# A change to a kernel

A Trainium2 kernel in Tile for eight cores. Each change is traced through the code before it is run; then its result is given, and at the end why.

## The inputs

From the reference program:

~~~python
kernel_name = 'mk_decoder_preln_d1_seqx_r2_84d666'
~~~

The reference program's inputs, by name, type and shape, before any split over the cores:

~~~text
x: bfloat16 [16, 100, 512]
ctx_1024: bfloat16 [16, 722, 512]
L0_attn_WQ: bfloat16 [512, 2048]
L0_attn_bQ: bfloat16 [2048]
L0_attn_WK: bfloat16 [512, 512]
L0_attn_bK: bfloat16 [512]
L0_attn_WV: bfloat16 [512, 2048]
L0_attn_bV: bfloat16 [2048]
L0_attn_WO: bfloat16 [512, 512]
L0_attn_bO: bfloat16 [512]
L0_attn_sink_scalars: bfloat16 [64]
L0_attn_v_nulls: bfloat16 [64, 32]
L0_xattn_Wq: bfloat16 [512, 512]
L0_xattn_bq: bfloat16 [512]
L0_xattn_Wk: bfloat16 [512, 512]
L0_xattn_bk: bfloat16 [512]
L0_xattn_Wv: bfloat16 [512, 512]
L0_xattn_bv: bfloat16 [512]
L0_xattn_Wo: bfloat16 [512, 512]
L0_xattn_bo: bfloat16 [512]
L0_ffn_w_freq_real: bfloat16 [512, 512]
L0_ffn_w_freq_imag: bfloat16 [512, 512]
L0_ffn_bias: bfloat16 [512]
~~~

## The kernel

This version passes the check below. Parts that the changes do not touch are left out, as marked.

~~~python
import numpy as np
import ml_dtypes
import concourse.bass as bass
from concourse import mybir
F32 = mybir.dt.float32
BF = mybir.dt.bfloat16
ALU = mybir.AluOpType
ACTF = mybir.ActivationFunctionType
AX = mybir.AxisListType
T = 100
KV = 722
HK = 361
NB = 2
BIG = float(2**40)
NEG = -30000.0
SCALE = float(1.0 / np.sqrt(np.float32(32.0)))
def input_shard_spec():
    ax = ("core_a", "core_b", "hbm")
    return {"x": (ax, None, None), "ctx_1024": (ax, None, None)}
def _tables():
    bf = ml_dtypes.bfloat16
    t = {}
# ... lines 23 to 31 left out
    eye = np.eye(128, dtype=np.float32)
    t["pa"] = np.concatenate([eye, -eye, rm, bones, np.cos(ang), np.sin(ang)], 1).astype(np.float32).astype(bf)
    q = np.arange(T)[:, None]
    k = np.arange(T)[None, :]
    dist = q - k
    masks = np.stack([(dist >= g) & (dist < h) for h, g in [(16, 0), (128, 16), (128, 0)]], 0)
    mb = np.where(masks, 0.0, NEG)
    zb = np.where((~masks).any(-1), 0.0, NEG)
    t["pb"] = np.concatenate(
        [
            mb.transpose(1, 0, 2).reshape(T, 300),
            masks.astype(np.float32).transpose(2, 0, 1).reshape(T, 300),
            (~masks).astype(np.float32).transpose(2, 0, 1).reshape(T, 300),
            np.repeat(zb.T[:, :, None], 16, 2).reshape(T, 48),
        ],
        1,
    ).astype(np.float32).astype(bf)
    sel = np.zeros((33, 10, T), np.float32)
    for r, row in enumerate((0, 1, 2, 3, 4, 32, 5, 6, 7, 8)):
        sel[row, r, :] = 4.0 if r == 3 else 1.0
    t["sel"] = sel.astype(bf)
    ne = np.zeros((65, 48, 101), np.float32)
    for h in range(48):
        ne[h % 16, h, :] = -1.0
    t["negE"] = ne.astype(bf)
    n = np.arange(512)
    w = 2 * np.pi * ((n[:, None] * n[None, :]) % 512) / 512.0
    co, si = np.cos(w), np.sin(w)
    def cut(ms, width):
        a = np.stack([m.reshape(4, 128, 512 // width, width) for m in ms], 0)
        return a.transpose(3, 2, 1, 0, 4).reshape(512 // width, 128, -1).astype(np.float32).astype(bf)
    t["fq"] = cut([co, si, -co], 128)
    t["fm"] = cut([co, si], 256)
    return t
def kernel(tc, ins, outs):
# ... lines 67 to 69 left out
    with (
        tc.sbuf_pool(name="const", bufs=1) as cp,
        tc.sbuf_pool(name="work", bufs=2) as wp,
        tc.sbuf_pool(name="topk", bufs=3) as kp,
        tc.psum_pool(name="ps", bufs=1) as pp,
    ):
        lane = {"mode": 0, "n": 0}
        def b1(shape, dtype=F32, name="b1", tag="bx"):
            if lane["mode"] == 0:
                tag = ("b1", "bx")[lane["n"] % 2]
                lane["n"] += 1
            full = pp.tile([128, 512] if dtype == F32 else [128, 1024], dtype, name=name, tag=tag, bufs=2)
            n = int(np.prod(shape[1:]))
            v = full[0 : shape[0], 0:n]
            if len(shape) == 3:
                v = v.rearrange("p (a b) -> p a b", a=shape[1])
            elif len(shape) == 4:
                v = v.rearrange("p (a b c) -> p a b c", a=shape[1], b=shape[2])
            return v
        def b2(name, tag):
            return pp.tile([128, 2, 512], F32, name=name, tag=tag, bufs=1)
        blk = tc.block(schedule_with_timeline_sim=True)
        blk.__enter__()
        nc.scalar.preload_act_table_set("natural_log_exp_and_others")
        pid = nc.sync.partition_id()
        x_sb = cp.tile([T, NB, 512], BF, name="x_sb")
        nc.sync.dma_start(out=x_sb[:, 0, :], in_=ins["x"][0])
        def load_const(k, eng):
            a = dram[k]
            tl = cp.tile(list(a.shape), BF, name="c_" + k)
            eng.dma_start(out=tl[:], in_=a[:])
            return tl
        def load_w(name, c0, c1, tag, eng, slot=None):
            tl = cp.tile([128, 4, c1 - c0], BF, name=tag, tag=slot or tag)
            eng.dma_start(out=tl[:], in_=ins[name][:, c0:c1].rearrange("(c p) o -> p c o", p=128))
            return tl
        def tload_w(name, tag):
            tl = cp.tile([128, 4, 512], BF, name=tag)
            nc.sync.dma_start_transpose(out=tl[:], in_=ins[name][:, :])
            return tl
        brow = cp.tile([65, 512], BF, name="brow")
        nc.vector.memset(brow[:], 0.0)
        sel = cp.tile([65, 10, T], BF, name="c_sel")
        nc.vector.memset(sel[32:64], 0.0)
        nc.vector.memset(sel[64:65], 0.0)
        negE = cp.tile([65, 48, 101], BF, name="c_negE")
        def brows(r0, name, nr, eng):
            eng.dma_start(out=brow[r0 : r0 + nr, :], in_=ins[name][0 : nr * 512].rearrange("(r o) -> r o", r=nr))
        pa = load_const("pa", nc.sync)
        nc.sync.dma_start(out=sel[0:33], in_=dram["sel"][:])
        brows(8, "L0_attn_bK", 1, nc.sync)
        brows(5, "L0_attn_bQ", 3, nc.sync)
        nc.sync.dma_start(out=x_sb[:, 1, :], in_=ins["x"][1])
        ident, nident, rot, bones = (pa[:, i * 128 : (i + 1) * 128] for i in range(4))
        cosT = pa[:, 512 : 512 + T]
        sinT = pa[:, 512 + T : 512 + 2 * T]
        wk = load_w("L0_attn_WK", 0, 512, "wk", nc.sync)
        wq = [load_w("L0_attn_WQ", 0, 512, "wq0", nc.sync)]
        pb = load_const("pb", nc.sync)
        wv = [load_w("L0_attn_WV", 0, 512, "wv0", nc.sync)]
        nc.sync.dma_start(out=negE[:], in_=dram["negE"][:])
        for i in (1, 2):
            wq.append(load_w("L0_attn_WQ", i * 512, (i + 1) * 512, f"wq{i}", nc.sync))
            wv.append(load_w("L0_attn_WV", i * 512, (i + 1) * 512, f"wv{i}", nc.sync))
        maskb = pb[:, 0:300].rearrange("p (a k) -> p a k", a=3)
        maskT = pb[:, 300:600].rearrange("p (a k) -> p a k", a=3)
        nmaskT = pb[:, 600:900].rearrange("p (a k) -> p a k", a=3)
        zb = pb[:, 900:948]
        brows(3, "L0_attn_bO", 1, nc.scalar)
        brows(4, "L0_ffn_bias", 1, nc.scalar)
        rowt = cp.tile([36, 128], BF, name="rowt")
        def rows(r0, name, n0, n1):
            nr = (n1 - n0) // 128
            nc.gpsimd.dma_start(
                out=rowt[r0 : r0 + nr, :], in_=ins[name][n0:n1].rearrange("(r p) -> r p", p=128)
            )
        va = [cp.tile([101, 48, 33], BF, name=f"va{b}") for b in range(NB)]
        nc.gpsimd.memset(va[0][:, :, 32:33], 1.0)
        sinkrow = cp.tile([65, 48], BF, name="sinkrow")
        nc.gpsimd.dma_start(out=sinkrow[64:65, :], in_=ins["L0_attn_sink_scalars"][0:48][None, :])
        sinkb = cp.tile([T, 48], BF, name="sinkb")
        nc.gpsimd.dma_start(out=sinkb[:], in_=ins["L0_attn_sink_scalars"][0:48].partition_broadcast(T))
        kz = [[cp.tile([128, 4, T], BF, name=f"kz{b}{j}") for j in range(4)] for b in range(NB)]
        for j in range(4):
            nc.gpsimd.memset(kz[0][j][:], 0.0)
        vn = cp.tile([1, 48, 32], BF, name="vn", tag="vx00")
        bvr = cp.tile([1, 48, 32], BF, name="bvr", tag="vx01")
# ... lines 157 to 169 left out
        nc.gpsimd.dma_start(
            out=rowt[20:24, :].rearrange("r (j d) -> r j d", d=32),
            in_=ins["L0_attn_sink_scalars"][48:64].rearrange("(r j) -> r j", j=4)[:, :, None].to_broadcast([4, 4, 32]),
        )
        ctxT = [cp.tile([128, 4, 736], BF, name=f"ctxT{b}") for b in range(NB)]
        xwkT = tload_w("L0_xattn_Wk", "xwkT")
        nc.sync.dma_start_transpose(out=ctxT[0][:, :, 0:720], in_=ins["ctx_1024"][0][0:720, :])
        xwqT = tload_w("L0_xattn_Wq", "xwqT")
        wv.append(load_w("L0_attn_WV", 1536, 2048, "wv3", nc.sync))
        wo = load_w("L0_attn_WO", 0, 512, "wo", nc.sync)
        xwvT = tload_w("L0_xattn_Wv", "xwvT")
        nc.sync.dma_start_transpose(out=ctxT[1][:, :, 0:720], in_=ins["ctx_1024"][1][0:720, :])
        xwoT = tload_w("L0_xattn_Wo", "xwoT")
        ctail = cp.tile([2, NB, 512], BF, name="ctail")
        nc.gpsimd.dma_start(out=ctail[:], in_=ins["ctx_1024"][:, 720:722, :].rearrange("b k c -> k b c"))
        xbo = cp.tile([33, 512], BF, name="xbo")
        nc.gpsimd.dma_start(out=xbo[32:33, :], in_=ins["L0_xattn_bo"][:][None, :])
        nc.gpsimd.dma_start(out=va[1][100:101, :, 0:32], in_=vn[:])
        for j in range(4):
            nc.gpsimd.memset(kz[1][j][:], 0.0)
        nc.gpsimd.memset(va[1][:, :, 32:33], 1.0)
        pcol = cp.tile([128, 36], F32, name="pcol")
        bqs = cp.tile([128, 4], F32, name="bqs")
        zt = cp.tile([T, 48], F32, name="zt")
        c3a = cp.tile([128, 4], F32, name="c3a")
        o3c = cp.tile([128, 4], F32, name="o3c")
        def do_tanh(dst, src, tmp):
            nc.scalar.activation(out=tmp, in_=src, func=ACTF.Exp, scale=2.0)
            nc.vector.tensor_scalar(out=tmp, in0=tmp, scalar1=1.0, scalar2=None, op0=ALU.add)
            nc.vector.reciprocal(tmp, tmp)
            nc.vector.tensor_scalar(out=dst, in0=tmp, scalar1=-2.0, scalar2=1.0, op0=ALU.mult, op1=ALU.add)
        def prep_sinks():
            th1 = cp.tile([T, 48], F32, name="th1")
            do_tanh(zt[:], sinkb[:], th1[:])
            nc.vector.tensor_tensor(out=zt[:], in0=zt[:], in1=zb, op=ALU.max)
            th2 = cp.tile([65, 48], F32, name="th2")
            do_tanh(negE[64:65, :, 100], sinkrow[64:65, :], th2[64:65, :])
        def prep_cols():
            pt = b1([128, 36], BF, "pcol_ps")
            nc.tensor.transpose(pt, rowt[:], ident[0:36, 0:36])
            nc.vector.tensor_copy(out=pcol[:], in_=pt)
            nc.vector.tensor_scalar(out=bqs[:], in0=pcol[:, 0:4], scalar1=SCALE, scalar2=None, op0=ALU.mult)
            ts3 = cp.tile([128, 4], F32, name="ts3")
            th3 = cp.tile([128, 4], F32, name="th3")
            do_tanh(ts3[:], pcol[:, 20:24], th3[:])
            mx3 = cp.tile([128, 4], F32, name="mx3")
            nc.vector.tensor_scalar(out=mx3[:], in0=ts3[:], scalar1=0.0, scalar2=None, op0=ALU.max)
            nc.scalar.activation(out=c3a[:], in_=mx3[:], func=ACTF.Exp, scale=-1.0)
            c3b = cp.tile([128, 4], F32, name="c3b")
            nc.vector.tensor_sub(c3b[:], ts3[:], mx3[:])
            nc.scalar.activation(out=c3b[:], in_=c3b[:], func=ACTF.Exp)
            z3 = cp.tile([128, 4], F32, name="z3")
            nc.vector.scalar_tensor_tensor(out=z3[:], in0=c3a[:], scalar=float(T), in1=c3b[:], op0=ALU.mult, op1=ALU.add)
            nc.vector.reciprocal(z3[:], z3[:])
            nc.vector.tensor_mul(c3a[:], c3a[:], z3[:])
            nc.vector.tensor_mul(c3b[:], c3b[:], z3[:])
            nc.vector.scalar_tensor_tensor(out=o3c[:], in0=pcol[:, 12:16], scalar=float(T), in1=c3a[:], op0=ALU.mult, op1=ALU.mult)
            nc.vector.tensor_mul(c3b[:], c3b[:], pcol[:, 16:20])
            nc.vector.tensor_add(o3c[:], o3c[:], c3b[:])
            for br in range(3):
                nc.gpsimd.tensor_tensor(out=o3c[:], in0=o3c[:], in1=pcol[:, 24 + 4 * br : 28 + 4 * br], op=ALU.add)
        def layernorm(src, dst, nm):
            st = wp.tile([T, 6], F32, name="st" + nm, tag="lnst")
            mv = wp.tile([T, 2], F32, name="mv" + nm, tag="lnmv")
            rs = wp.tile([T, 1], F32, name="rs" + nm, tag="lnrs")
            nc.vector.bn_stats(out=st[:], in_=src)
            nc.vector.bn_aggr(out=mv[:], in_=st[:])
            nc.vector.tensor_scalar(out=rs[:], in0=mv[:, 1:2], scalar1=1e-5, scalar2=None, op0=ALU.add)
            nc.scalar.activation(out=rs[:], in_=rs[:], func=ACTF.Ln)
            nc.scalar.activation(out=rs[:], in_=rs[:], func=ACTF.Exp, scale=-0.5)
            nc.vector.tensor_scalar(
                out=dst, in0=src, scalar1=mv[:, 0:1], scalar2=rs[:, 0:1], op0=ALU.subtract, op1=ALU.mult
            )
        def transpose4(src, dst, nm):
            ps = b1([128, 4, T], BF, "tp" + nm)
            for c in range(4):
                nc.tensor.transpose(ps[:, c, :], src[:, c * 128 : (c + 1) * 128], ident[0:T, 0:T])
            nc.vector.tensor_copy(out=dst, in_=ps)
        epsq = cp.tile([128, 1], F32, name="epsq")
        nc.vector.memset(epsq[:], float(np.finfo(np.float32).eps))
        onec = cp.tile([128, 1], BF, name="onec")
        nc.vector.memset(onec[:], 1.0)
        xT = [cp.tile([128, 4, T], BF, name=f"xT{b}") for b in range(NB)]
        qh = [cp.tile([128, 12, T], BF, name=f"qh{b}") for b in range(NB)]
        mxT = [[cp.tile([65, T], BF, name=f"mxT{b}{r}") for r in range(3)] for b in range(NB)]
# ... lines 255 to 258 left out
        x1 = [cp.tile([T, 512], F32, name=f"x1_{b}") for b in range(NB)]
        xs = [cp.tile([128, 4], BF, name=f"xs{b}") for b in range(NB)]
        obs = [[None] * 3 for b in range(NB)]
        def xprep(b):
            xn = wp.tile([T, 512], BF, name="xn", tag="xn")
            layernorm(x_sb[:, b, :], xn[:], f"a{b}")
            transpose4(xn, xT[b][:], f"a{b}")
            ps = b1([128, 4], F32, "xsps")
            for c in range(4):
                nc.tensor.matmul(ps[:, c : c + 1], lhsT=xn[:, c * 128 : (c + 1) * 128], rhs=onec[0:T, :], start=True, stop=True)
            nc.vector.tensor_copy(out=xs[b][:], in_=ps)
            yield
        pend = {}
        def qk_a(b, w, row, un):
            ps = b1([128, 4, T], F32, "qkps")
            for g in range(4):
                for c in range(4):
                    nc.tensor.matmul(
                        ps[:, g, :], lhsT=w[:, c, g * 128 : (g + 1) * 128], rhs=xT[b][:, c, :], start=(c == 0), stop=False
                    )
                nc.tensor.matmul(
                    ps[:, g, :], lhsT=brow[:, g * 128 : (g + 1) * 128], rhs=sel[:, row, :], start=False, stop=True
                )
            a = wp.tile([128, 4, T], BF, name="qka", tag="qka", bufs=4)
            nc.scalar.copy(out=a[:], in_=ps)
            sq = wp.tile([128, 4, T], BF, name="qksq", tag="qksq", bufs=3)
            nc.scalar.activation(out=sq[:], in_=ps, func=ACTF.Square)
            pend[b, un] = (a, sq)
            yield
        def qk_b(b, un):
            a, sq = pend.pop((b, un))
            rt = b1([128, 4, T], F32, "rt")
            nc.tensor.matmul(rt, lhsT=rot, rhs=a[:], start=True, stop=True)
            ss = b1([128, 4, T], F32, "ss")
            nc.tensor.matmul(ss, lhsT=bones, rhs=sq[:], start=True, stop=True)
            rs = wp.tile([128, 4, T], F32, name="qkrs", tag="qkrs", bufs=2)
            if un is None:
                nc.scalar.activation(out=rs[:], in_=ss, func=ACTF.Ln)
            else:
                nc.scalar.activation(out=rs[:], in_=ss, func=ACTF.Ln, scale=1.0 / 32.0, bias=epsq[:, 0:1])
            rsb = wp.tile([128, 4, T], BF, name="qkrsb", tag="qkrsb", bufs=2)
            nc.scalar.activation(out=rsb[:], in_=rs[:], func=ACTF.Exp, scale=-0.5)
            c4 = cosT[:, None, :].to_broadcast([128, 4, T])
            s4 = sinT[:, None, :].to_broadcast([128, 4, T])
            t1 = wp.tile([128, 4, T], BF, name="qkt1", tag="qkt1", bufs=2)
            nc.vector.tensor_tensor(out=t1[:], in0=a[:], in1=c4, op=ALU.mult)
            t2 = wp.tile([128, 4, T], BF, name="qkt2", tag="qkt2", bufs=2)
            nc.vector.tensor_tensor(out=t2[:], in0=rt, in1=s4, op=ALU.mult)
            nc.vector.tensor_tensor(out=t1[:], in0=t1[:], in1=t2[:], op=ALU.add)
            if un is None:
                for j in range(4):
                    sl = slice(32 * j, 32 * j + 32)
                    eng = nc.vector
                    eng.tensor_tensor(out=kz[b][j][sl], in0=t1[sl], in1=rsb[sl], op=ALU.mult)
            else:
                nc.vector.tensor_tensor(out=qh[b][:, un : un + 4, :], in0=t1[:], in1=rsb[:], op=ALU.mult)
            yield
        def values(b, br):
            ps = b1([T, 512], F32, "vps")
            for c in range(4):
                nc.tensor.matmul(ps, lhsT=xT[b][:, c, :], rhs=wv[br][:, c, :], start=(c == 0), stop=(c == 3))
            nc.scalar.copy(
                out=va[b][0:T, br * 16 : (br + 1) * 16, 0:32], in_=ps.rearrange("p (h d) -> p h d", d=32)
            )
            yield
        o3 = [cp.tile([128, 4], F32, name=f"o3{b}") for b in range(NB)]
        def branch3(b):
            ps = b1([128, 4], F32, "v3ps")
            for g in range(4):
                for c in range(4):
                    nc.tensor.matmul(
                        ps[:, g : g + 1], lhsT=wv[3][:, c, g * 128 : (g + 1) * 128], rhs=xs[b][:, c : c + 1],
                        start=(c == 0), stop=(c == 3),
                    )
            nc.vector.tensor_tensor(out=o3[b][:], in0=ps, in1=c3a[:], op=ALU.mult)
            nc.vector.tensor_tensor(out=o3[b][:], in0=o3[b][:], in1=o3c[:], op=ALU.add)
            yield
        e0s = {}
        def attn_s(b, br, wide):
            mxa = wp.tile([T, 16], F32, name="mxa", tag="mxa", bufs=2)
            step = 2 if wide else 1
            for g0 in range(0, 4, step):
                if wide:
                    full = b2("sps", ("s1", "s2")[g0 // 2])
                    pss = [full[0:T, w, 0 : 4 * T].rearrange("p (j t) -> p j t", j=4) for w in range(2)]
                else:
                    pss = [b1([T, 4, T], F32, "sps")]
                for w, ps in enumerate(pss):
                    g = g0 + w
                    nc.tensor.matmul(
                        ps, lhsT=ident[0:T, 0:T], rhs=maskb[:, br : br + 1, :].to_broadcast([T, 4, T]),
                        start=True, stop=False,
                    )
                    for j in range(4):
                        nc.tensor.matmul(
                            ps[:, j, :], lhsT=qh[b][:, br * 4 + g, :], rhs=kz[b][j][:, g, :], start=False, stop=(j == 3)
                        )
                if wide:
                    nc.vector.tensor_reduce(
                        out=mxa[:, g0 * 4 : g0 * 4 + 8].rearrange("p (w j) -> p w j", w=2),
                        in_=full[0:T, :, 0 : 4 * T].rearrange("p w (j t) -> p w j t", j=4), axis=AX.X, op=ALU.max,
                    )
                else:
                    nc.vector.tensor_reduce(out=mxa[:, g0 * 4 : g0 * 4 + 4], in_=pss[0], axis=AX.X, op=ALU.max)
                yield
            mxb = wp.tile([T, 16], BF, name="mxb", tag="mxb")
            nc.vector.tensor_tensor(out=mxb[:], in0=mxa[:], in1=zt[:, br * 16 : br * 16 + 16], op=ALU.max)
            pst = b1([16, T], BF, "mxtps")
            nc.tensor.transpose(pst, mxb[:], ident[0:T, 0:T])
            nc.vector.tensor_copy(out=mxT[b][br][0:16, :], in_=pst)
            e0 = wp.tile([T, 16], F32, name="e0", tag="e0", bufs=4)
            nc.scalar.activation(out=e0[:], in_=mxb[:], func=ACTF.Exp, scale=-1.0)
            e0s[b, br] = e0
            yield
        def attn_o(b, br):
            e0 = e0s.pop((b, br))
            ob = wp.tile([T, 16, 32], BF, name=f"ob{br}", tag=f"ob{br}", bufs=2)
            obs[b][br] = ob
            pts = []
            def st(g):
                un = br * 4 + g
                ps = b1([101, 4, T], F32, "stps")
                for j in range(4):
                    nc.tensor.matmul(
                        ps[:, j, :], lhsT=negE[:, un * 4 + j, :], rhs=mxT[b][br][:], start=(j == 0), stop=False,
                        skip_group_check=True,
                    )
                for j in range(4):
                    nc.tensor.matmul(
                        ps[0:T, j, :], lhsT=kz[b][j][:, g, :], rhs=qh[b][:, un, :], start=False, stop=(j == 3),
                        skip_group_check=True,
                    )
                pt_ = wp.tile([101, 4, T], BF, name="pT", tag="pT", bufs=5)
                nc.scalar.activation(out=pt_[:], in_=ps, func=ACTF.Exp)
                (nc.vector if b == 0 or br == 2 else nc.gpsimd).tensor_tensor(
                    out=pt_[0:T], in0=pt_[0:T], in1=maskT[:, br : br + 1, :].to_broadcast([T, 4, T]), op=ALU.mult
                )
                pts.append(pt_)
            def u(hf):
                h0 = br * 16 + hf * 8
                ups = b1([T, 8, 33], F32, "ups")
                nc.tensor.matmul(ups, lhsT=nmaskT[:, br, :], rhs=va[b][0:T, h0 : h0 + 8, :], start=True, stop=True)
                eu = wp.tile([T, 8, 33], BF, name="eu", tag="eu", bufs=3)
                nc.vector.tensor_tensor(
                    out=eu[:], in0=ups, in1=e0[:, hf * 8 : hf * 8 + 8, None].to_broadcast([T, 8, 33]), op=ALU.mult
                )
                return eu
            def o(hf, eu):
                h0 = br * 16 + hf * 8
                ops = b1([T, 8, 33], F32, "ops")
                nc.tensor.matmul(ops, lhsT=ident[0:T, 0:T], rhs=eu[:], start=True, stop=False)
                for h in range(8):
                    nc.tensor.matmul(
                        ops[:, h, :], lhsT=pts[hf * 2 + h // 4][:, h % 4, :], rhs=va[b][:, h0 + h, :], start=False,
                        stop=(h == 7),
                    )
                rz = wp.tile([T, 8], F32, name="rz", tag="rz")
                nc.vector.reciprocal(rz[:], ops[:, :, 32])
                nc.vector.tensor_tensor(
                    out=ob[:, hf * 8 : hf * 8 + 8, :], in0=ops[:, :, 0:32],
                    in1=rz[:, :, None].to_broadcast([T, 8, 32]), op=ALU.mult,
                )
            eu0 = u(0)
            st(0)
            yield
            st(1)
            yield
            eu1 = u(1)
            st(2)
            yield
            o(0, eu0)
            st(3)
            yield
            o(1, eu1)
            yield
        def attn_end(b):
            ot = b1([128, 4, T], F32, "otps")
            for g in range(4):
                for br in range(3):
                    nc.tensor.matmul(
                        ot[:, g, :], lhsT=obs[b][br][:].rearrange("p h d -> p (h d)")[:, g * 128 : (g + 1) * 128],
                        rhs=ident[0:T, 0:T], start=(br == 0), stop=(br == 2),
                    )
            oT = wp.tile([128, 4, T], BF, name="oT", tag="oT")
            nc.vector.tensor_tensor(
                out=oT[:], in0=ot, in1=o3[b][:, :, None].to_broadcast([128, 4, T]), op=ALU.add
            )
            ps = b1([T, 512], F32, "wops")
            nc.tensor.matmul(ps, lhsT=sel[:, 3, :], rhs=brow[:], start=True, stop=False)
            for c in range(4):
                nc.tensor.matmul(ps, lhsT=oT[:, c, :], rhs=wo[:, c, :], start=False, stop=(c == 3))
            nc.vector.scalar_tensor_tensor(
                out=x1[b][:], in0=ps, scalar=0.25, in1=x_sb[:, b, :], op0=ALU.mult, op1=ALU.add
            )
            yield
        def self_attn(b, wide):
            yield from qk_a(b, wk, 9, None)
            yield from qk_a(b, wq[0], 6, 0)
            yield from qk_b(b, None)
            yield from qk_b(b, 0)
            yield from qk_a(b, wq[1], 7, 4)
            yield from values(b, 0)
            if b == 0:
                prep_sinks()
            yield from attn_s(b, 0, wide)
            yield from qk_b(b, 4)
            yield from qk_a(b, wq[2], 8, 8)
            yield from attn_s(b, 1, wide)
            yield from attn_o(b, 0)
            yield from qk_b(b, 8)
            yield from values(b, 1)
            yield from attn_s(b, 2, wide)
            yield from attn_o(b, 1)
            yield from values(b, 2)
            if b == 0:
                prep_cols()
            yield from branch3(b)
            yield from attn_o(b, 2)
            yield from attn_end(b)
        kT = [cp.tile([128, 4, KV], BF, name=f"kT{b}") for b in range(NB)]
        vx = [None, None]
        def ctx_tail(b):
            ps = b1([128, 4, 2], BF, "ctps")
            for c in range(4):
                nc.tensor.transpose(ps[:, c, :], ctail[0:2, b, c * 128 : (c + 1) * 128], ident[0:2, 0:2])
            nc.vector.tensor_copy(out=ctxT[b][:, :, 720:722], in_=ps)
        def ctx_k(b, g, tag):
            if tag is None:
                pss = [b1([128, HK], F32, "kps") for hf in range(2)]
            else:
                full = b2("kps", tag)
                pss = [full[:, hf, 0:HK] for hf in range(2)]
            for hf in range(2):
                for c in range(4):
                    nc.tensor.matmul(
                        pss[hf], lhsT=xwkT[:, c, g * 128 : (g + 1) * 128],
                        rhs=ctxT[b][:, c, hf * HK : (hf + 1) * HK], start=(c == 0), stop=(c == 3),
                    )
                if tag is None:
                    nc.scalar.activation(
                        out=kT[b][:, g, hf * HK : (hf + 1) * HK], in_=pss[hf], func=ACTF.Identity, bias=pcol[:, 4 + g : 5 + g]
                    )
            if tag is not None:
                nc.scalar.activation(
                    out=kT[b][:, g, :].rearrange("p (a k) -> p a k", a=2), in_=full[:, :, 0:HK], func=ACTF.Identity,
                    bias=pcol[:, 4 + g : 5 + g],
                )
        def ctx_v(b, m):
            n = min(128, KV - m * 128)
            if vx[b] is None:
                vx[b] = [cp.tile([128, 3, 512], BF, name="vx1", tag=(("vx00", "vx01"), ("wv1", "wv3"))[b][h]) for h in range(2)]
            ps = b1([n, 512], F32, "xvps")
            for c in range(4):
                nc.tensor.matmul(
                    ps, lhsT=ctxT[b][:, c, m * 128 : m * 128 + n], rhs=xwvT[:, c, :], start=(c == 0), stop=(c == 3)
                )
            nc.scalar.copy(out=vx[b][m // 3][0:n, m % 3, :], in_=ps)
        qz = [cp.tile([128, 4, 3, 4, 32], BF, name=f"qz{b}") for b in range(NB)]
        qr = cp.tile([128, 8 * 144], BF, name="qr")
        for b in range(NB):
            nc.gpsimd.memset(qz[b][:], 0.0)
        nc.gpsimd.memset(qr[:], 0.0)
        qrv = qr[:].rearrange("p (a n) -> p a n", n=144)
        def xq(b):
            xn = wp.tile([T, 512], BF, name="xn2", tag="xn")
            layernorm(x1[b][:], xn[:], f"b{b}")
            xnT = wp.tile([128, 4, T], BF, name="xnT", tag="xnT")
            transpose4(xn, xnT[:], f"b{b}")
            qt = wp.tile([128, 4, T], BF, name="qt", tag="qt", bufs=1)
            for g in range(4):
                ps = b1([128, T], F32, "xqps")
                for c in range(4):
                    nc.tensor.matmul(
                        ps, lhsT=xwqT[:, c, g * 128 : (g + 1) * 128], rhs=xnT[:, c, :], start=(c == 0), stop=(c == 3)
                    )
                if b == 0:
                    for j in range(4):
                        sl = slice(32 * j, 32 * j + 32)
                        src = ps[sl, 0:96].rearrange("p (i s) -> p i s", s=32)
                        if j % 2:
                            nc.scalar.activation(
                                out=qz[b][sl, g, :, j, :], in_=src, func=ACTF.Identity, scale=SCALE, bias=bqs[sl, g : g + 1]
                            )
                        else:
                            nc.vector.tensor_scalar(
                                out=qz[b][sl, g, :, j, :], in0=src, scalar1=SCALE, scalar2=bqs[sl, g : g + 1],
                                op0=ALU.mult, op1=ALU.add,
                            )
                n0 = 96 if b == 0 else 0
                nc.scalar.activation(
                    out=qt[:, g, n0:T], in_=ps[:, n0:T], func=ACTF.Identity, scale=SCALE, bias=bqs[:, g : g + 1]
                )
            for j in range(4):
                sl = slice(32 * j, 32 * j + 32)
                if b:
                    nc.gpsimd.tensor_copy(
                        out=qz[b][sl, :, :, j, :], in_=qt[sl, :, 0:96].rearrange("p g (i s) -> p g i s", s=32)
                    )
                nc.gpsimd.tensor_copy(out=qrv[sl, 4 * b : 4 * b + 4, 4 * j : 4 * j + 4], in_=qt[sl, :, 96:T])
        es = [cp.tile([128, 768], BF, name=f"es{i}") for i in range(2)]
        for e in es:
            nc.gpsimd.memset(e[:, KV:768], 0.0)
        aoT = [cp.tile([128, 4, T], BF, name=f"aoT{b}") for b in range(NB)]
        cst = cp.tile([128, 2], F32, name="cst")
# ... lines 563 to 566 left out
        WW = H2 + 24
        vio = cp.tile([128, 25, 3], F32, name="vio")
        def scores(ps, parts, more):
            for hf in range(2):
                for n, (lhs, kt) in enumerate(parts):
                    nc.tensor.matmul(
                        ps[:, hf, 0:HK], lhsT=lhs, rhs=kt[:, hf * HK : (hf + 1) * HK],
                        start=(n == 0), stop=(n == len(parts) - 1 and not more),
                    )
        def st_scores(t):
            s1 = b2("s1", "s1")
            scores(s1, t["parts"], False)
            s = kp.tile([128, 2, HK], F32, name="s", tag="s", bufs=4)
            nc.scalar.copy(out=s[:], in_=s1[:, :, 0:HK])
            t["s"] = s
        def st_fold(t):
            s = t["s"]
            hi = kp.tile([128, HK], F32, name="hi", tag="hi", bufs=2)
            nc.vector.tensor_tensor(out=hi[:], in0=s[:, 0, :], in1=s[:, 1, :], op=ALU.max)
            lo = kp.tile([128, HK], F32, name="lo", tag="lo", bufs=2)
            nc.gpsimd.tensor_tensor(out=lo[:], in0=s[:, 0, :], in1=hi[:], op=ALU.subtract)
            nc.gpsimd.tensor_tensor(out=lo[:], in0=lo[:], in1=s[:, 1, :], op=ALU.add)
            w = kp.tile([128, WW], F32, name="w", tag="w", bufs=3)
            nc.vector.tensor_tensor(out=w[:, 0:H3], in0=hi[:, 0:H3], in1=hi[:, H2:HK], op=ALU.max)
            nc.gpsimd.tensor_copy(out=w[:, H3:H2], in_=hi[:, H3:H2])
            lo2 = kp.tile([128, H3], F32, name="lo2", tag="lo2", bufs=2)
# ... lines 593 to 598 left out
        def st_top(t):
# ... lines 600 to 603 left out
            m8 = kp.tile([128, 32], F32, name="m8", tag="m8", bufs=2)
            v = kp.tile([128, WW], F32, name="v", tag="v", bufs=1)
# ... lines 606 to 617 left out
        def st_top_plain(t):
            s = t["s"][:].rearrange("p a k -> p (a k)")
            m8 = kp.tile([128, 32], F32, name="m8", tag="m8", bufs=2)
            v = cp.tile([128, KV], F32, name="vp", tag="wq0")
# ... lines 622 to 630 left out
        def cut_bias(t, m8):
            bt = kp.tile([128, 4], F32, name="bt", tag="bt", bufs=4)
            nc.vector.tensor_tensor(out=bt[:, 0:2], in0=m8[:, 0:32:31], in1=cst[:], op=ALU.mult)
            nc.vector.scalar_tensor_tensor(
                out=bt[:, 3:4], in0=bt[:, 0:1], scalar=BIG * 2.0**-22, in1=bt[:, 1:2], op0=ALU.mult, op1=ALU.add
            )
            t["bt"] = bt
        def st_exp(t):
            bt = t["bt"]
            r_ = kp.tile([128, 2, HK], BF, name="r", tag="r", bufs=2)
# ... lines 641 to 646 left out
            z = kp.tile([128, 2], F32, name="z", tag="z", bufs=2)
# ... lines 648 to 652 left out
            dg = kp.tile([128, 128], BF, name="dg", tag="dg", bufs=2)
            nc.gpsimd.tensor_scalar(out=dg[:], in0=ident, scalar1=z[:, 1:2], scalar2=1.0, op0=ALU.mult, op1=ALU.mult)
            t["e"], t["dg"] = e, dg
        def st_pv(t):
            e, dg = t["e"], t["dg"]
            pT = kp.tile([128, 6, 128], BF, name="xpT", tag="xpT", bufs=2)
# ... lines 659 to 707 left out
        def ffn_m():
# ... lines 709 to 716 left out
            ml = cp.tile([128, 256], BF, name="ml")
            nc.scalar.mul(out=ml[:], in_=ps, mul=1.0 / 512.0)
            mg = cp.tile([128, 8, 256], BF, name="mg", tag="wv2")
# ... lines 720 to 724 left out
        mine = [cp.tile([T, 512 + 4 * b], BF, name=f"mine{b}") for b in range(NB)]
        fb = []
        def bias_row():
            bvc = cp.tile([128, 4], BF, name="bvc")
            nc.vector.tensor_copy(out=bvc[:], in_=pcol[:, 8:12])
            psf = b1([128, 512], F32, "brps")
            ps = psf[32:33, :]
            for c in range(4):
                nc.tensor.matmul(ps, lhsT=bvc[:, c : c + 1], rhs=xwoT[:, c, :], start=(c == 0), stop=(c == 3))
            nc.vector.tensor_tensor(out=brow[32:33, :], in0=ps, in1=xbo[32:33, :], op=ALU.add)
            ps = b1([T, 512], F32, "bbps")
            nc.tensor.matmul(ps, lhsT=sel[:, 5, :], rhs=brow[:], start=True, stop=True)
            fbb = cp.tile([T, 2, 512], BF, name="fbb", tag="wo")
            fb.append(fbb[:, 1, :])
            nc.scalar.copy(out=fbb[:, 0, :], in_=ps)
            for b in range(NB):
                nc.gpsimd.tensor_tensor(out=x1[b][:], in0=x1[b][:], in1=fbb[:, 0, :], op=ALU.add)
            ps = b1([T, 512], F32, "fbps")
            nc.tensor.matmul(ps, lhsT=sel[:, 4, :], rhs=brow[:], start=True, stop=True)
            nc.scalar.copy(out=fbb[:, 1, :], in_=ps)
            nc.gpsimd.memset(mine[1][:, 512:516], 0.0)
        def tail(b):
# ... lines 747 to 749 left out
            x2 = wp.tile([T, 512], F32, name="x2", tag="x2", bufs=1)
            nc.vector.tensor_tensor(out=x2[:], in0=ps, in1=x1[b][:], op=ALU.add)
            xn = wp.tile([T, 512], BF, name="xn3", tag="xn")
            layernorm(x2[:], xn[:], f"c{b}")
            nc.gpsimd.tensor_tensor(out=x2[:], in0=x2[:], in1=fb[0], op=ALU.add)
            xnT = wp.tile([128, 4, T], BF, name="xnT3", tag="xnT")
# ... lines 756 to 760 left out
        def gather(b):
            with tc.collective(replica_groups=[list(range(8))], shared_outs=[every[b][:]], sems=1) as cc:
                (recv,) = cc.sems
                cc.remote_dma_broadcast_einops(every[b][:], mine[b][:], remote_sem=recv, repeat="R p f -> S p R f")
                cc.wait_inc(recv, 16, acquire=[every[b][:]])
            nc.sync.dma_start(out=out[:, :, :].rearrange("(r b) t c -> b t r c", b=NB)[b], in_=every[b][:, :, 0:512])
        def drain(*gens):
            for g_ in gens:
                for _ in g_:
                    pass
        def ctx(b):
            ctx_tail(b)
            for g in range(4):
                ctx_k(b, g, None)
                yield
            for m in range(6):
                ctx_v(b, m)
                yield
        drain(xprep(0), xprep(1))
        first, second, kv0 = self_attn(0, True), self_attn(1, True), ctx(0)
        done = object()
        n = 0
        while next(first, done) is not done:
            n += 1
            if n > 4:
                next(second, None)
        next(kv0)
        xq(0)
        for _ in range(3):
            next(second, None)
            next(kv0)
        drain(second)
        lane["mode"] = 1
        ff = {}
        def ff_load():
            wfr = load_w("L0_ffn_w_freq_real", 0, 512, "wfr", nc.sync, "wk")
            wfi = load_w("L0_ffn_w_freq_imag", 0, 512, "wfi", nc.sync, "wq0")
            fq = cp.tile([128, 4, 3, 128], BF, name="fq", tag="wq1")
            nc.sync.dma_start(
                out=fq[:].rearrange("p a b c -> p (a b c)"),
                in_=dram["fq"][bass.ds(pid // 2, 1), :, :].rearrange("o p f -> p (o f)"),
            )
            fm = cp.tile([128, 4, 2, 256], BF, name="fm", tag="wq2")
            nc.sync.dma_start(
                out=fm[:].rearrange("p a b c -> p (a b c)"),
                in_=dram["fm"][bass.ds(pid % 2, 1), :, :].rearrange("o p f -> p (o f)"),
            )
            q = cp.tile([128, 2, 4, 128], BF, name="fqq", tag="wv0")
            ff.update(wfr=wfr, wfi=wfi, fq=fq, fm=fm, q=q)
            bias_row()
        def extras():
            yield from kv0
            ctx_tail(1)
            for g in range(4):
                ctx_k(1, g, None)
                yield
            xq(1)
            yield
            for m in range(6):
                ctx_v(1, m)
                yield
        def mixing():
            ff_load()
            yield
            yield from ffn_q(0)
            yield from ffn_q(1)
            ffn_m()
            yield
        tiles = [
            dict(kind=(b, g, i), parts=[(qz[b][:, g, i].rearrange("p j s -> p (j s)"), kT[b][:, g])])
            for b in range(NB) for g in range(4) for i in range(3)
        ]
# ... lines 833 to 837 left out
        NT = len(tiles)
        for n in range(NT + 4):
# ... lines 840 to 856 left out
            if n == 21:
                every = [
                    cp.tile([T, 8, 512 + 4 * b], BF, name=f"every{b}", tag=("ctxT0", "c_negE")[b]) for b in range(NB)
# ... lines 860 to 862 left out
        vm = cp.tile([128, 1], F32, name="vm")
        nc.vector.tensor_reduce(out=vm[:], in_=vio[:].rearrange("p n c -> p (n c)"), axis=AX.X, op=ALU.max)
        vb = cp.tile([128, 1], BF, name="vb")
# ... lines 866 to 871 left out
        vs = cp.tile([1, 1], F32, name="vs")
        nc.vector.tensor_reduce(out=vs[:], in_=every[1][0:1, :, 512], axis=AX.X, op=ALU.max)
        vi = cp.tile([1, 1], mybir.dt.int32, name="vi")
# ... lines 875 to 887 left out
~~~

## The check

Each version is built for the chip and then run in the instruction-level simulator with its race detector on. The run must end, and the outputs must be finite and agree with the reference within bounds. A version can fail by a data race, a semaphore race, a deadlock, NaN or inf, wrong values, a read of memory that it has not written, or a refusal by the build. The simulator fills memory that was never written with NaN and refuses most reads of bytes that still belong to an earlier tile. Tile gives a tile its slot at its first write; tiles of one tag take their slots in the order in which the code first writes them, while other ready work may be reordered; a deadlock over slots is found when the kernel is built.

## Change 1, to the kernel above

~~~diff
--- before.py
+++ after.py
@@ -46,8 +46,8 @@
         ],
         1,
     ).astype(np.float32).astype(bf)
-    sel = np.zeros((33, 10, T), np.float32)
-    for r, row in enumerate((0, 1, 2, 3, 4, 32, 5, 6, 7, 8)):
+    sel = np.zeros((33, 11, T), np.float32)
+    for r, row in enumerate((0, 1, 2, 3, 4, 32, 5, 6, 7, 8, 9)):
         sel[row, r, :] = 4.0 if r == 3 else 1.0
     t["sel"] = sel.astype(bf)
     ne = np.zeros((65, 48, 101), np.float32)
@@ -73,7 +73,7 @@
         tc.sbuf_pool(name="topk", bufs=3) as kp,
         tc.psum_pool(name="ps", bufs=1) as pp,
     ):
-        lane = {"mode": 0, "n": 0}
+        lane = {"mode": 0, "n": 0, "m": 0}
         def b1(shape, dtype=F32, name="b1", tag="bx"):
             if lane["mode"] == 0:
                 tag = ("b1", "bx")[lane["n"] % 2]
@@ -86,7 +86,10 @@
             elif len(shape) == 4:
                 v = v.rearrange("p (a b c) -> p a b c", a=shape[1], b=shape[2])
             return v
-        def b2(name, tag):
+        def b2(name, tag=None):
+            if tag is None:
+                tag = ("s1", "s2")[lane["m"] % 2]
+                lane["m"] += 1
             return pp.tile([128, 2, 512], F32, name=name, tag=tag, bufs=1)
         blk = tc.block(schedule_with_timeline_sim=True)
         blk.__enter__()
@@ -109,24 +112,24 @@
             return tl
         brow = cp.tile([65, 512], BF, name="brow")
         nc.vector.memset(brow[:], 0.0)
-        sel = cp.tile([65, 10, T], BF, name="c_sel")
+        sel = cp.tile([65, 11, T], BF, name="c_sel")
         nc.vector.memset(sel[32:64], 0.0)
         nc.vector.memset(sel[64:65], 0.0)
         negE = cp.tile([65, 48, 101], BF, name="c_negE")
         def brows(r0, name, nr, eng):
             eng.dma_start(out=brow[r0 : r0 + nr, :], in_=ins[name][0 : nr * 512].rearrange("(r o) -> r o", r=nr))
         pa = load_const("pa", nc.sync)
+        nc.sync.dma_start(out=x_sb[:, 1, :], in_=ins["x"][1])
+        wk = load_w("L0_attn_WK", 0, 512, "wk", nc.sync)
         nc.sync.dma_start(out=sel[0:33], in_=dram["sel"][:])
         brows(8, "L0_attn_bK", 1, nc.sync)
         brows(5, "L0_attn_bQ", 3, nc.sync)
-        nc.sync.dma_start(out=x_sb[:, 1, :], in_=ins["x"][1])
         ident, nident, rot, bones = (pa[:, i * 128 : (i + 1) * 128] for i in range(4))
         cosT = pa[:, 512 : 512 + T]
         sinT = pa[:, 512 + T : 512 + 2 * T]
-        wk = load_w("L0_attn_WK", 0, 512, "wk", nc.sync)
         wq = [load_w("L0_attn_WQ", 0, 512, "wq0", nc.sync)]
+        wv = [load_w("L0_attn_WV", 0, 512, "wv0", nc.sync)]
         pb = load_const("pb", nc.sync)
-        wv = [load_w("L0_attn_WV", 0, 512, "wv0", nc.sync)]
         nc.sync.dma_start(out=negE[:], in_=dram["negE"][:])
         for i in (1, 2):
             wq.append(load_w("L0_attn_WQ", i * 512, (i + 1) * 512, f"wq{i}", nc.sync))
@@ -137,6 +140,8 @@
         zb = pb[:, 900:948]
         brows(3, "L0_attn_bO", 1, nc.scalar)
         brows(4, "L0_ffn_bias", 1, nc.scalar)
+        brows(9, "L0_xattn_bq", 1, nc.scalar)
+        brows(32, "L0_xattn_bo", 1, nc.scalar)
         rowt = cp.tile([36, 128], BF, name="rowt")
         def rows(r0, name, n0, n1):
             nr = (n1 - n0) // 128
@@ -182,14 +187,11 @@
         xwoT = tload_w("L0_xattn_Wo", "xwoT")
         ctail = cp.tile([2, NB, 512], BF, name="ctail")
         nc.gpsimd.dma_start(out=ctail[:], in_=ins["ctx_1024"][:, 720:722, :].rearrange("b k c -> k b c"))
-        xbo = cp.tile([33, 512], BF, name="xbo")
-        nc.gpsimd.dma_start(out=xbo[32:33, :], in_=ins["L0_xattn_bo"][:][None, :])
         nc.gpsimd.dma_start(out=va[1][100:101, :, 0:32], in_=vn[:])
         for j in range(4):
             nc.gpsimd.memset(kz[1][j][:], 0.0)
         nc.gpsimd.memset(va[1][:, :, 32:33], 1.0)
         pcol = cp.tile([128, 36], F32, name="pcol")
-        bqs = cp.tile([128, 4], F32, name="bqs")
         zt = cp.tile([T, 48], F32, name="zt")
         c3a = cp.tile([128, 4], F32, name="c3a")
         o3c = cp.tile([128, 4], F32, name="o3c")
@@ -208,7 +210,6 @@
             pt = b1([128, 36], BF, "pcol_ps")
             nc.tensor.transpose(pt, rowt[:], ident[0:36, 0:36])
             nc.vector.tensor_copy(out=pcol[:], in_=pt)
-            nc.vector.tensor_scalar(out=bqs[:], in0=pcol[:, 0:4], scalar1=SCALE, scalar2=None, op0=ALU.mult)
             ts3 = cp.tile([128, 4], F32, name="ts3")
             th3 = cp.tile([128, 4], F32, name="th3")
             do_tanh(ts3[:], pcol[:, 20:24], th3[:])
@@ -339,7 +340,7 @@
             step = 2 if wide else 1
             for g0 in range(0, 4, step):
                 if wide:
-                    full = b2("sps", ("s1", "s2")[g0 // 2])
+                    full = b2("sps")
                     pss = [full[0:T, w, 0 : 4 * T].rearrange("p (j t) -> p j t", j=4) for w in range(2)]
                 else:
                     pss = [b1([T, 4, T], F32, "sps")]
@@ -375,24 +376,31 @@
             ob = wp.tile([T, 16, 32], BF, name=f"ob{br}", tag=f"ob{br}", bufs=2)
             obs[b][br] = ob
             pts = []
-            def st(g):
-                un = br * 4 + g
-                ps = b1([101, 4, T], F32, "stps")
-                for j in range(4):
-                    nc.tensor.matmul(
-                        ps[:, j, :], lhsT=negE[:, un * 4 + j, :], rhs=mxT[b][br][:], start=(j == 0), stop=False,
-                        skip_group_check=True,
-                    )
-                for j in range(4):
-                    nc.tensor.matmul(
-                        ps[0:T, j, :], lhsT=kz[b][j][:, g, :], rhs=qh[b][:, un, :], start=False, stop=(j == 3),
-                        skip_group_check=True,
-                    )
-                pt_ = wp.tile([101, 4, T], BF, name="pT", tag="pT", bufs=5)
-                nc.scalar.activation(out=pt_[:], in_=ps, func=ACTF.Exp)
-                (nc.vector if b == 0 or br == 2 else nc.gpsimd).tensor_tensor(
-                    out=pt_[0:T], in0=pt_[0:T], in1=maskT[:, br : br + 1, :].to_broadcast([T, 4, T]), op=ALU.mult
+            def st(hf):
+                full = b2("stps")
+                for w in range(2):
+                    g = 2 * hf + w
+                    un = br * 4 + g
+                    ps = full[0:101, w, 0 : 4 * T].rearrange("p (j t) -> p j t", j=4)
+                    for j in range(4):
+                        nc.tensor.matmul(
+                            ps[:, j, :], lhsT=negE[:, un * 4 + j, :], rhs=mxT[b][br][:], start=(j == 0), stop=False,
+                            skip_group_check=True,
+                        )
+                    for j in range(4):
+                        nc.tensor.matmul(
+                            ps[0:T, j, :], lhsT=kz[b][j][:, g, :], rhs=qh[b][:, un, :], start=False, stop=(j == 3),
+                            skip_group_check=True,
+                        )
+                pt_ = wp.tile([101, 8, T], BF, name="pT", tag="pT", bufs=3)
+                nc.scalar.activation(
+                    out=pt_[:].rearrange("p (w j) t -> p w (j t)", w=2), in_=full[0:101, :, 0 : 4 * T], func=ACTF.Exp
                 )
+                for w in range(2):
+                    sl = slice(4 * w, 4 * w + 4)
+                    nc.gpsimd.tensor_tensor(
+                        out=pt_[0:T, sl], in0=pt_[0:T, sl], in1=maskT[:, br : br + 1, :].to_broadcast([T, 4, T]), op=ALU.mult
+                    )
                 pts.append(pt_)
             def u(hf):
                 h0 = br * 16 + hf * 8
@@ -409,7 +417,7 @@
                 nc.tensor.matmul(ops, lhsT=ident[0:T, 0:T], rhs=eu[:], start=True, stop=False)
                 for h in range(8):
                     nc.tensor.matmul(
-                        ops[:, h, :], lhsT=pts[hf * 2 + h // 4][:, h % 4, :], rhs=va[b][:, h0 + h, :], start=False,
+                        ops[:, h, :], lhsT=pts[hf][:, h, :], rhs=va[b][:, h0 + h, :], start=False,
                         stop=(h == 7),
                     )
                 rz = wp.tile([T, 8], F32, name="rz", tag="rz")
@@ -421,13 +429,10 @@
             eu0 = u(0)
             st(0)
             yield
+            eu1 = u(1)
             st(1)
             yield
-            eu1 = u(1)
-            st(2)
-            yield
             o(0, eu0)
-            st(3)
             yield
             o(1, eu1)
             yield
@@ -443,6 +448,7 @@
             nc.vector.tensor_tensor(
                 out=oT[:], in0=ot, in1=o3[b][:, :, None].to_broadcast([128, 4, T]), op=ALU.add
             )
+            yield
             ps = b1([T, 512], F32, "wops")
             nc.tensor.matmul(ps, lhsT=sel[:, 3, :], rhs=brow[:], start=True, stop=False)
             for c in range(4):
@@ -464,14 +470,14 @@
             yield from qk_b(b, 4)
             yield from qk_a(b, wq[2], 8, 8)
             yield from attn_s(b, 1, wide)
+            if b == 0:
+                prep_cols()
             yield from attn_o(b, 0)
             yield from qk_b(b, 8)
             yield from values(b, 1)
             yield from attn_s(b, 2, wide)
             yield from attn_o(b, 1)
             yield from values(b, 2)
-            if b == 0:
-                prep_cols()
             yield from branch3(b)
             yield from attn_o(b, 2)
             yield from attn_end(b)
@@ -522,32 +528,32 @@
         def xq(b):
             xn = wp.tile([T, 512], BF, name="xn2", tag="xn")
             layernorm(x1[b][:], xn[:], f"b{b}")
+            yield
             xnT = wp.tile([128, 4, T], BF, name="xnT", tag="xnT")
             transpose4(xn, xnT[:], f"b{b}")
+            yield
+            ps = b1([128, 4, T], F32, "xqps")
+            for g in range(4):
+                for c in range(4):
+                    nc.tensor.matmul(
+                        ps[:, g, :], lhsT=xwqT[:, c, g * 128 : (g + 1) * 128], rhs=xnT[:, c, :], start=(c == 0), stop=False
+                    )
+                nc.tensor.matmul(
+                    ps[:, g, :], lhsT=brow[:, g * 128 : (g + 1) * 128], rhs=sel[:, 10, :], start=False, stop=True
+                )
             qt = wp.tile([128, 4, T], BF, name="qt", tag="qt", bufs=1)
-            for g in range(4):
-                ps = b1([128, T], F32, "xqps")
-                for c in range(4):
-                    nc.tensor.matmul(
-                        ps, lhsT=xwqT[:, c, g * 128 : (g + 1) * 128], rhs=xnT[:, c, :], start=(c == 0), stop=(c == 3)
-                    )
-                if b == 0:
-                    for j in range(4):
-                        sl = slice(32 * j, 32 * j + 32)
-                        src = ps[sl, 0:96].rearrange("p (i s) -> p i s", s=32)
-                        if j % 2:
-                            nc.scalar.activation(
-                                out=qz[b][sl, g, :, j, :], in_=src, func=ACTF.Identity, scale=SCALE, bias=bqs[sl, g : g + 1]
-                            )
-                        else:
-                            nc.vector.tensor_scalar(
-                                out=qz[b][sl, g, :, j, :], in0=src, scalar1=SCALE, scalar2=bqs[sl, g : g + 1],
-                                op0=ALU.mult, op1=ALU.add,
-                            )
-                n0 = 96 if b == 0 else 0
-                nc.scalar.activation(
-                    out=qt[:, g, n0:T], in_=ps[:, n0:T], func=ACTF.Identity, scale=SCALE, bias=bqs[:, g : g + 1]
-                )
+            n0 = 96 if b == 0 else 0
+            if b == 0:
+                for j in range(4):
+                    sl = slice(32 * j, 32 * j + 32)
+                    src = ps[sl, :, 0:96].rearrange("p g (i s) -> p g i s", s=32)
+                    if j % 2:
+                        nc.scalar.mul(out=qz[b][sl, :, :, j, :], in_=src, mul=SCALE)
+                    else:
+                        nc.vector.tensor_scalar(
+                            out=qz[b][sl, :, :, j, :], in0=src, scalar1=SCALE, scalar2=None, op0=ALU.mult
+                        )
+            nc.scalar.mul(out=qt[:, :, n0:T], in_=ps[:, :, n0:T], mul=SCALE)
             for j in range(4):
                 sl = slice(32 * j, 32 * j + 32)
                 if b:
@@ -555,6 +561,7 @@
                         out=qz[b][sl, :, :, j, :], in_=qt[sl, :, 0:96].rearrange("p g (i s) -> p g i s", s=32)
                     )
                 nc.gpsimd.tensor_copy(out=qrv[sl, 4 * b : 4 * b + 4, 4 * j : 4 * j + 4], in_=qt[sl, :, 96:T])
+            yield
         es = [cp.tile([128, 768], BF, name=f"es{i}") for i in range(2)]
         for e in es:
             nc.gpsimd.memset(e[:, KV:768], 0.0)
@@ -731,7 +738,7 @@
             ps = psf[32:33, :]
             for c in range(4):
                 nc.tensor.matmul(ps, lhsT=bvc[:, c : c + 1], rhs=xwoT[:, c, :], start=(c == 0), stop=(c == 3))
-            nc.vector.tensor_tensor(out=brow[32:33, :], in0=ps, in1=xbo[32:33, :], op=ALU.add)
+            nc.vector.tensor_tensor(out=brow[32:33, :], in0=ps, in1=brow[32:33, :], op=ALU.add)
             ps = b1([T, 512], F32, "bbps")
             nc.tensor.matmul(ps, lhsT=sel[:, 5, :], rhs=brow[:], start=True, stop=True)
             fbb = cp.tile([T, 2, 512], BF, name="fbb", tag="wo")
@@ -784,11 +791,11 @@
             n += 1
             if n > 4:
                 next(second, None)
-        next(kv0)
-        xq(0)
-        for _ in range(3):
+            if n > 24 and n % 3 == 0:
+                next(kv0)
+        for _ in xq(0):
             next(second, None)
-            next(kv0)
+            next(kv0, None)
         drain(second)
         lane["mode"] = 1
         ff = {}
@@ -814,8 +821,7 @@
             for g in range(4):
                 ctx_k(1, g, None)
                 yield
-            xq(1)
-            yield
+            yield from xq(1)
             for m in range(6):
                 ctx_v(1, m)
                 yield
~~~

### Trace

1. Hunks in order.
 - Table `sel`: [33,10,T] becomes [33,11,T], new index 10 on row 9.
 - `lane["m"]`, and `b2` with `tag=None` alternating s1/s2 (2 PSUM banks each, bufs=1).
 - `c_sel` tile to [65,11,T]; the loads of x[1], `wk` and `wv0` move earlier on the sync queue.
 - New `brows(9, "L0_xattn_bq")` and `brows(32, "L0_xattn_bo")` on the scalar queue; `xbo` and `bqs` removed.
 - `attn_s`: `b2("sps")` with the alternating tag.
 - `st(hf)`: two groups of heads per two-bank tile; `pT` is [101,8,T] with bufs=3; masks always on gpsimd; `o` reads `pts[hf][:, h, :]`; `attn_o` yields 4 times.
 - `attn_end`: one more yield. `prep_cols` moves before `attn_o(0)`.
 - `xq`: a generator, one PSUM tile, bias by matmul, SCALE afterwards.
 - `bias_row`: adds `brow[32:33]` in place of `xbo`.
 - Driver: `kv0` advances when `n > 24 and n % 3 == 0`, then beside `xq(0)`; `extras` uses `yield from xq(1)`.

2. Table and bias rows. The enumeration gives r=5 to row 32, r=6..9 to rows 5..8 and r=10 to row 9, so indices 0..9 are unchanged. `sel[row, r, :] = 4.0 if r == 3` leaves r=10 at 1.0. Does every row of `sel[:, 10, :]` have a writer? `sel[0:33]` comes by DMA, and rows 32..63 and row 64 from the memsets; the overlap on row 32 is memset first, DMA second in the code, and Tile tracks that write-after-write. `brow` is zeroed entirely before the new row DMAs. So the K=65 product is finite and adds exactly bq.

3. Does bo in `brow` row 32 leak into earlier matmuls? Users before `bias_row` are sel indices 6..9 (rows 5..8), 3 (row 3) and 10 (row 9); each has 0 on row 32, and bo is finite. Index 5 is used only after `out=brow[32:33, :], in0=ps, in1=brow[32:33, :]`, which makes bo plus the folded bias as before. That operation is exact in place, both operands start at partition 32, and only one is in PSUM. HWDGE cannot cast, as the Trainium skill's DMA page says. Could the biases need one? The other inputs (`x`, the weights, `L0_attn_bO`, `L0_ffn_bias`) already go through sync or scalar queues into BF tiles, so a cast on these two alone is not indicated.

4. DMA moves. `wk` is loaded before `ident` is named, but `load_w` uses neither. `wv` is a list before the `append` loop. Only the queue order changes; consumers wait through Tile.

5. `st(hf)`. For hf=0, w=0,1 give g=0,1; hf=1 gives g=2,3. Each g has its own bank, 4*100*4 = 1600 bytes of 2048. In a bank, start occurs on j=0 only, over 101 partitions (four quadrants). The Trainium skill's PSUM page says this clears the bits of the whole bank on the written quadrants, so j=1..3 overwrite clear columns and the `kz` matmuls then add. The second group's start is in the other bank and cannot clear the first. Exp reads [101,2,400] and writes the view "p w (j t)" of [101,8,T]: same count and order.

6. Indexing in `o`. The old read was `pts[hf*2 + h//4][:, h % 4]`; the new tile has head 4w+j at position h with w=h//4. For h=0 this is w=0,j=0; h=5 is w=1,j=1; h=7 is w=1,j=3. They match. Row 100 stays unmasked since the masks write `pt_[0:T, sl]`. GpSimd touches SBUF only here, so the operand is legal.

7. Slots over `pT` (3) and `eu` (3): can two generators hold four? Yields of `self_attn`: six up to `values(b,0)`, 9 after `attn_s(0)`, 11, 14 after `attn_s(1)`, 18 after `attn_o(0)`, 20, 23, 27 after `attn_o(1)`, 29 after `branch3`, 33, 35. The second starts at n=5, so it trails by 4.
 `attn_o` windows of the first are 15-18, 24-27, 30-33; of the second, in n, 19-22, 28-31, 34-37. Overlap at n=30,31: second st0 at 28, st1 at 29, first st0 at 30, second o(0) at 30, first st1 at 31, second o(1) at 31. The fourth `pT` waits for o(0), which reads tiles already written and needs nothing from the fourth. The fourth `eu` waits for the same o(0), traced earlier. No cycle.

8. s1/s2 alternation. `sps` is written by matmuls and read by one reduce in the same trip; `stps` likewise by one Exp. A stalled Exp waits only for `pT`, covered in step 7. A later `sps` on that tag waits behind it, and `o` needs only b1/bx. PSUM stays 2+2+2+2 = 8 banks. Left-out calls with explicit tags remain valid.

9. Driver. `first` yields 35 times; n%3==0 above 24 is 27, 30, 33, so three `next(kv0)`: K0, K1, K2. `ctx` yields 10 times, so no StopIteration. `xq(0)` yields 3 times, giving K3, V0, V1. The second gets 31 nexts, then 3, then `drain` finishes it. Is `pcol` written before `ctx_k`? `prep_cols` is traced at n=15, K0 at n=27. Its inputs in `rowt` are loaded in code before any generator runs. V0 writes tag vx00, whose former tile `vn` has its printed reader in the preload DMA to `va[1]`; other lines of that area are left out.

10. Pace of `extras`, since the main loop is left out. Before: 6 remaining V, 4 K, 1 `xq`, 6 V = 17 yields. After: 4+4+3+6 = 17. The end of `xq(1)` stays at the 11th yield and the V steps of b=1 stay at 12..17, so whatever rate the loop uses, `qz[1]` and `vx[1]` are written no later. K of b=1 comes two steps earlier. The layernorm read of `x1[1]` also moves to step 9, farther ahead of the add in `bias_row`, not behind it.

11. `xq` body. Groups for g=0..3 share one bank in sequence, each closed by its bias matmul before the next start; clearing bits leaves finished data, so columns g survive. Old value SCALE*ps + SCALE*bq equals the new SCALE*(ps+bq). `src` has shape [32,4,3,32], as does `qz[b][sl, :, :, j, :]` of [128,4,3,4,32]; partitions start at 32j on both sides. ACT and DVE alternate over quadrants of one bank, which Tile serialises per bank. `qt` columns written are 96..99 for b=0 and all for b=1, exactly those read by gpsimd.

12. `attn_end`: `oT` has bufs=2 and one live tile per b. Space: `pT` +800, `sel` about +200, `xbo` -1024, `bqs` smaller; total not above before.

13. `bqs` and `xbo`: all printed uses are gone. A use in unseen lines cannot be judged.

14. Weighing. No fault met. The riskiest new access is the fourth `pT`/`eu` tile shared by the two generators, closed by `o(0, eu0)`, which depends only on earlier tiles; next is the `extras` pace, closed by equal 17 yields. The forecast is that the version passes.

Verdict before the run: it passes the check (chance of passing: 85 in 100).

### Result

The version passed the check.

## Why change 1 passed

A near version read memory that it had not written, or went out of bounds:

~~~text
concourse.bass_interp.WorkerFailure: Worker process crashed during simulation: 1 (exit code 1), 2 (exit code 1), 3 (exit code 1), 4 (exit code 1), 5 (exit code 1), 6 (exit code 1), 7 (exit code 1), 8 (exit code 1)
Worker 1 raised RuntimeError: Attempt to read data for sbuf tensor pcol_202 (id: 43) accessed memory that's uninitialized
(The other workers' errors are in this exception's `raised`, and on stderr.)
~~~

From that version to this one:

~~~diff
--- before.py
+++ after.py
@@ -120,15 +120,15 @@
             eng.dma_start(out=brow[r0 : r0 + nr, :], in_=ins[name][0 : nr * 512].rearrange("(r o) -> r o", r=nr))
         pa = load_const("pa", nc.sync)
+        nc.sync.dma_start(out=x_sb[:, 1, :], in_=ins["x"][1])
         wk = load_w("L0_attn_WK", 0, 512, "wk", nc.sync)
         nc.sync.dma_start(out=sel[0:33], in_=dram["sel"][:])
         brows(8, "L0_attn_bK", 1, nc.sync)
         brows(5, "L0_attn_bQ", 3, nc.sync)
-        nc.sync.dma_start(out=x_sb[:, 1, :], in_=ins["x"][1])
         ident, nident, rot, bones = (pa[:, i * 128 : (i + 1) * 128] for i in range(4))
         cosT = pa[:, 512 : 512 + T]
         sinT = pa[:, 512 + T : 512 + 2 * T]
         wq = [load_w("L0_attn_WQ", 0, 512, "wq0", nc.sync)]
+        wv = [load_w("L0_attn_WV", 0, 512, "wv0", nc.sync)]
         pb = load_const("pb", nc.sync)
-        wv = [load_w("L0_attn_WV", 0, 512, "wv0", nc.sync)]
         nc.sync.dma_start(out=negE[:], in_=dram["negE"][:])
         for i in (1, 2):
@@ -471,4 +471,6 @@
             yield from qk_a(b, wq[2], 8, 8)
             yield from attn_s(b, 1, wide)
+            if b == 0:
+                prep_cols()
             yield from attn_o(b, 0)
             yield from qk_b(b, 8)
@@ -477,6 +479,4 @@
             yield from attn_o(b, 1)
             yield from values(b, 2)
-            if b == 0:
-                prep_cols()
             yield from branch3(b)
             yield from attn_o(b, 2)
~~~

`ctx_k` reads `bias=pcol[:, 4 + g : 5 + g]`, and `pcol` has one printed writer, the copy in `prep_cols`. The driver now runs `next(kv0)` when `n > 24 and n % 3 == 0`, so the first `ctx_k` is traced at n = 27, inside the loop that advances `first`.

Yields of `self_attn(0, True)`: 6 up to `values(b, 0)`, 9, 11, then 14 after the second `attn_s`. The moved `prep_cols()` therefore runs on the 15th `next(first)`, twelve trips before the read.

The near version has the same driver but leaves `prep_cols()` after `values(b, 2)`. That call ends at yield 28, so `pcol` is written on the 29th trip and `ctx_k` of g = 0 reads it at 27. The message names exactly that tile: `pcol_202` "accessed memory that's uninitialized". The message does not name the instruction, but this bias operand is the only printed read of `pcol` traced before that write.

The deciding rule comes from the check and the message: a read must follow a write in the traced code, because Tile cannot order a read after a write that comes later. In the kernel before the change, the first `next(kv0)` stood after the loop, hence after `prep_cols()` at either place. The other differing lines only reorder loads.

On a chip. No chip run of this version is shown, and a pass in the simulator leaves that open.

The trace in hindsight. Step 9 decided it: `prep_cols` at n=15 against K0 at n=27, both counts correct on recount. Step 14 ranked "the fourth `pT`/`eu` tile" as riskiest, while the near version broke on the `pcol` order that step 9 had closed. Step 10's "farther ahead of the add in `bias_row`" rests on the left-out main loop, and the claim in step 9 that all `rowt` loads precede the generators rests on partly left-out lines. The pass settles the doubts on slots, the cast in step 3, and the removed `bqs` and `xbo` of step 13.

To carry over. When a consumer generator is moved into a loop that advances its producer, count the yields on both sides and check that the producer's write is traced before the consumer's first read, as with `pcol` here.
